# Transformer block over image and text tokens with routed gated experts

A Trainium2 kernel in raw Bass, and a series of changes to it. Each change is traced through the code, then its result is given.

The kernel takes 32 sequences in eight groups of four through one block: token quantisation and patch embedding, layer norm, attention, a second norm, a three-way router and gated expert layers. Each engine runs its own program: group 0, a `Fori` over groups 1 to 6 (on SP 1 to 5, then group 6), then group 7. PE multiplies and transposes into eight PSUM banks, ACT evacuates banks and computes `Exp` and `Tanh`, DVE does the splits, norms, gates and combines, Pool adds the value bias and forms inverse deviations, and SP moves data. The tables `among` (13 attention steps) and `between` (24 expert steps) place work for this group, the next and the previous one into the same loops. Order between engines comes from semaphores, most of them wrapped in `Count`, whose `wait` asks for `g * per + k`.

## The inputs

The reference program's inputs, by name, type and shape:

~~~text
x: float32 [32, 3, 84, 84]
x_txt: int32 [32, 128]
L0_tok_conv_w: float32 [192, 3, 16, 16]
L0_tok_conv_b: float32 [192]
L0_tok_pos_table: float32 [1024, 192]
L0_txt_weight: float32 [50257, 192]
L0_attn_Wq: float32 [192, 192]
L0_attn_bq: float32 [192]
L0_attn_Wk: float32 [192, 192]
L0_attn_bk: float32 [192]
L0_attn_Wv: float32 [192, 192]
L0_attn_bv: float32 [192]
L0_attn_alphas: float32 [12, 6]
L0_ffn_shared_gate: float32 [192, 384]
L0_ffn_shared_up: float32 [192, 384]
L0_ffn_shared_down: float32 [384, 192]
L0_ffn_routed_gate: float32 [3, 192, 384]
L0_ffn_routed_up: float32 [3, 192, 384]
L0_ffn_routed_down: float32 [3, 384, 192]
L0_ffn_router_w: float32 [192, 3]
L0_ffn_routing_bias: float32 [3]
~~~

## The kernel

This version passes the check below. Parts that the changes do not touch are left out, as marked.

~~~python
from contextlib import ExitStack
import concourse.bass as bass
from concourse import mybir
ALU = mybir.AluOpType
ACT = mybir.ActivationFunctionType
F32 = mybir.dt.float32
F32R = mybir.dt.float32r
BF16 = mybir.dt.bfloat16
I32 = mybir.dt.int32
AX = mybir.AxisListType.X
P = 128
B = 32
NB = 4
G = B // NB
TXT = 128
IMG = 25
S = TXT + IMG
PAD = 160
COLS = NB * PAD
T = NB + 1
D = 192
HEADS = 12
HD = D // HEADS
QUADS = HEADS // 4
KCONV = 6
QKC = 2 * D // P
E = 4
CH = 3
EC = E * CH
HALF = COLS // 2
NORD = 6
LEVELS = 1024.0
QMIN, QMAX = -127.0, 126.0
ROUND = 12582912.0
EPS = 1e-5
C_QK, C_V, C_R, C_GU = 0, 2 * D, 3 * D, 3 * D + 4
WCOLS = 3664
WPIECE = WCOLS // 8
PROD_Q = [0, 1, 0, 1, 2, 0]
PROD_K = [0, 1, 1, 0, 0, 2]
# ... lines 41 to 44 left out
    def __init__(self, handle, per):
        self.handle, self.per = handle, per
    def wait(self, eng, g, k=None):
        eng.wait_ge(self.handle, g * self.per + (self.per if k is None else k))
def build(nc, a):
    ctx = ExitStack()
    with ctx:
        def sb(name, shape, dt=F32):
            return ctx.enter_context(nc.sbuf_tensor(name, shape, dt))
        def sem(name):
            return ctx.enter_context(nc.semaphore(name))
        def count(name, per):
            return Count(sem(name), per)
        ps = ctx.enter_context(nc.psum_tensor("ps", [P, 8, 512], F32))
        w_hi = sb("w_hi", [P, 2, WCOLS], F32R)
        w_lo = sb("w_lo", [P, 2, WCOLS], F32R)
        w_down = sb("w_down", [P, EC, D])
        w_conv = sb("w_conv", [P, KCONV, D])
        ident = sb("ident", [P, P])
# ... lines 64 to 75 left out
        stats = sb("stats", [P, 2, T, 6])
        mv = sb("mv", [P, 2, T, 2])
        var_eps = sb("var_eps", [P, 2, T])
        rstd = sb("rstd", [P, 2, T])
# ... lines 80 to 82 left out
        x2t = sb("x2t", [P, 3, COLS], F32R)
        qk_parts = sb("qk_parts", [P, QKC, 3, COLS], BF16)
        q_stack = sb("q_stack", [P, HEADS, COLS], BF16)
        k_stack = sb("k_stack", [P, HEADS, COLS], BF16)
        v_txt = sb("v_txt", [P, NB, HEADS, 32])
        v_img = sb("v_img", [P, NB, QUADS, 32])
        pick = sb("pick", [P, NB, 32])
        mx = sb("mx", [P, P])
        NM = NB * HEADS + NB * QUADS
        neg_max = sb("neg_max", [NM, 2, P], BF16)
        hid = sb("hid", [P, EC, COLS])
        flat = hid[:].rearrange("p e c -> p (e c)")
        prob_t = [flat[:, i * 4 * S:(i + 1) * 4 * S].rearrange("p (h c) -> p h c", h=4) for i in range(2)]
        prob_i = [flat[:, (8 + i) * S:(9 + i) * S] for i in range(2)]
        pos_in = flat[:, 3700:3700 + D]
        CT0 = EC // 2 * COLS - NB * QUADS * P
        ctxt = flat[:, CT0:CT0 + NB * QUADS * P].rearrange("p (b t c) -> p b t c", b=NB, t=QUADS)
        w_stage = [flat[:, i * 2 * WPIECE:(i + 1) * 2 * WPIECE].rearrange("p (k c) -> p k c", k=2) for i in range(4)]
        qk_rest_txt = sb("qk_rest_txt", [P, NB, TXT])
        qk_rest_img = sb("qk_rest_img", [P, NB, IMG])
        ctxi = sb("ctxi", [P, QUADS, P])
        rsum = sb("rsum", [P, HEADS])
        th = sb("th", [P, 2, HALF])
        hg = sb("hg", [P, 2, HALF])
        rt = sb("rt", [P, 8, T, 3])
        logits = sb("logits", [4, T * P])
        alpha_t = flat[0:NORD, 4580:4580 + HEADS]
        cheb = flat[0:NORD, 4600:4600 + NORD * S]
        q_tab = flat[0:HEADS, 5600:5600 + 3 * NORD * PAD // 2].bitcast(BF16).rearrange("h (n c) -> h n c", c=PAD)
        q_tab_rest = h2[0:HEADS].rearrange("h t d -> h (t d)")[:, 0:NORD * S]
        w_loaded = [sem(f"w_loaded{i}") for i in range(4)]
        w_high, w_split = sem("w_high"), sem("w_split")
        small_loaded, late_loaded, down_loaded, consts_ready, tab_ready, tab_stored = (sem(n) for n in ("small_loaded", "late_loaded", "down_loaded", "consts_ready", "tab_ready", "tab_stored"))
        tab_loaded, tab_mm, tab_part, tables_in, k_tail_in, pos_ready = sem("tab_loaded"), sem("tab_mm"), sem("tab_part"), sem("tables_in"), sem("k_tail_in"), sem("pos_ready")
        ids_in, patches_in, emb_in = count("ids_in", 16), count("patches_in", 16), count("emb_in", 16 * NB)
        conv_done = count("conv_done", 1)
        quant, img_tokens = count("quant", 1), count("img_tokens", 1)
        q_a, q_b, clear_done, eps_ready, passed = count("q_a", 1), count("q_b", 1), sem("clear_done"), sem("eps_ready"), sem("passed")
        ln_stat, ln_mv, ln_eps, rstd_ready = ([count(f"{n}{k}", T) for k in (1, 2)] for n in ("ln_stat", "ln_mv", "ln_eps", "rstd_ready"))
        tok_kept, v_biased = count("tok_kept", 1), count("v_biased", 1)
        xn1_normed = count("xn1_normed", T)
        xn1_done, x1t_done, x1_high, x1_split = count("xn1_done", T), count("x1t_done", T), count("x1_high", T), count("x1_split", T)
        xn2_done, x2t_done, x2_high, x2_split = count("xn2_done", T), count("x2t_done", T), count("x2_high", T), count("x2_split", T)
        qk_done, qk_high, qk_sub, qk_mid, qk_low = (count(n, 2 * QKC) for n in ("qk_done", "qk_high", "qk_sub", "qk_mid", "qk_low"))
        nm_stored = count("nm_stored", 16 * 3)
        parts_stored, stacks_in = count("parts_stored", 16 * 4), count("stacks_in", 16 * 9)
        v_mm, v_all_done, v_txt_done, v_img_mm, v_img_done = count("v_mm", NB + 1), count("v_all_done", 1), count("v_txt_done", NB), count("v_img_mm", 1), count("v_img_done", 1)
# ... lines 130 to 133 left out
        ct_done, ct_recip, ct_norm, added = count("ct_done", T), count("ct_recip", T), count("ct_norm", T), count("added", T)
        r_copied, r_turned = count("r_copied", 1), count("r_turned", 1)
        r_mm, r_z, r_exp, r_step, gates_ready = count("r_mm", 1), count("r_z", 1), count("r_exp", 1), count("r_step", 8), count("gates_ready", 1)
        gu_done, tanh_done, hg_done, hid_done = count("gu_done", 4 * EC), count("tanh_done", 2 * EC), count("hg_done", 2 * EC), count("hid_done", 2 * EC)
        down_done, comb_done, out_stored = count("down_done", E * T), count("comb_done", E * T), count("out_stored", 16 * (1 + NB))
        parts_d = nc.dram_tensor("parts_scratch", (2, 3, D, COLS), BF16).ap()
        nm_d = nc.dram_tensor("neg_max_scratch", (2, NB, HEADS, S), BF16).ap()
        qtab_d = nc.dram_tensor("qtab_scratch", (3, NORD, HEADS, NB, PAD), BF16).ap()
        QK_BANK = [7, 6]
        GU_BANKS = [(0, 1), (3, 4), (2, 5)]
        V_BANK = [6, 4, 6, 3]
        CTX_BANK = [6, 6, 6, 6, 7]
        X2_BANK = [7, 7, 7, 7, 6]
        X1_BANK = [6, 7, 6, 7, 6]
        def between(j):
            return {0: [("ctx", 4)], 1: [("norm1", 2)], 2: [("x1", 0), ("norm1", 3)], 3: [("x1", 1), ("norm1", 4)], 4: [("x1", 2), ("norm2", 3)],
                    5: [("x1", 3), ("norm2", 4)], 6: [("x1", 4)], 7: [("x2", 3)], 8: [("x2", 4)],
                    9: [("qk", 0), ("qk", 1)], 10: [("qk", 2), ("qk", 3)], 11: [("qk", 4), ("qk", 5)],
                    13: [("router", 0)], 15: [("logits", 0), ("gates", 0)], 16: [("gates", 1)], 17: [("gates", 2)],
                    18: [("gates", 3)], 19: [("gates", 4)], 20: [("gates", 5)]}.get(j, [])
        NORMED_EARLY = 2
        def among(s):
            return {0: [("quant", 1)], 1: [("quant", 2)], 2: [("stat", 0), ("stat", 1)], 3: [("stat", 2), ("stat", 3)],
                    4: [("ctx", 0)], 5: [("stat", 4)], 6: [("norm2", 0)] + [("mv", t) for t in range(T)],
                    7: [("x2", 0), ("ctx", 1)], 8: [("norm1", 0)],
                    9: [("norm2", 1), ("norm1", 1)], 10: [("ctx", 2)], 11: [("x2", 1)],
                    12: [("norm2", 2), ("unit", E * T - 2), ("x2", 2), ("unit", E * T - 1), ("ctx", 3)]}.get(s, [])
        FIRST = 2 * T
        WITH_VALUES = FIRST + 4
        SLOT = [1, 3, 5, 9]
        def unit(u, tail=False):
            v = u % FIRST
            if u < FIRST:
                bank = 6 + v % 2
            elif tail:
                bank = 2 + v % 2
            else:
                bank = 2 if u < WITH_VALUES - 1 else 7 if u < WITH_VALUES + len(SLOT) else 5 if u == E * T - 2 else 2
            return v // 2, v % 2 + 2 * (u // FIRST), bank
        def unit_after(s):
            return [WITH_VALUES + i for i in range(len(SLOT)) if SLOT[i] == s]
        PV_BANK = [5, 2]
        out_g = a["out"].rearrange("(g b) s d -> g b s d", b=NB)
        def qk_source(i):
            if i % 2 == 0:
                return ps[:, QK_BANK[i % 2], 0:NB * TXT].rearrange("p (b c) -> p b c", b=NB)
            return ps[:, QK_BANK[i % 2], 0:NB * 32].rearrange("p (b c) -> p b c", b=NB)[:, :, 0:IMG]
        def qk_part(i, k):
            c = slice(0, TXT) if i % 2 == 0 else slice(TXT, S)
            return qk_parts[:, i // 2, k].rearrange("p (b c) -> p b c", b=NB)[:, :, c]
        def qk_rest_of(i):
            return qk_rest_txt[:] if i % 2 == 0 else qk_rest_img[:]
        def pass_waits(eng):
            eng.sem_inc(passed, 1)
        block = ctx.enter_context(nc.Block())
        @block.sync
        def _(sp):
# ... lines 191 to 198 left out
            SHARES = [(0, 0, P, 0, 0), (1, 0, D - P, 0, P), (1, D - P, P, 1, 0), (2, 0, P, 1, 2 * P - D)]
            def load_product(stack, qk, i, parts):
                sp.dma_start(stack[HD * i:HD * (i + len(parts))].rearrange("r h c -> r (h c)"),
                             parts_d[qk, parts[0]:parts[-1] + 1].rearrange("s (d h) c -> (s d) (h c)", d=HD)
                             ).then_inc(stacks_in.handle, 16)
# ... lines 204 to 236 left out
            def store_out(n):
                comb_done.wait(sp, n, FIRST + 2 * NB)
                pass_waits(sp)
                sp.dma_start(out_g[n, :, IMG:S, :].rearrange("b s d -> s b d"), h2[:, 0:NB, :]
                             ).then_inc(out_stored.handle, 16)
                comb_done.wait(sp, n)
                pass_waits(sp)
                for b in range(NB):
                    sp.dma_start(out_g[n, b, 0:IMG, :], h2[32 * b:32 * b + IMG, NB, :]
                                 ).then_inc(out_stored.handle, 16)
# ... lines 247 to 276 left out
            def group(g, first=False, left=2):
                load_neg_max(g)
                if left > 1:
                    load_tokens(g + 2)
                if not first:
                    store_out(g - 1)
                if left:
                    exchange(g + 1)
# ... lines 285 to 293 left out
        def _(pool):
# ... lines 295 to 309 left out
            def add_v_bias(n):
                tok_kept.wait(pool, n)
                nc.gpsimd.tensor_tensor(h1[:], h1[:], v_bias[:].unsqueeze(1).broadcast_to([P, T, D]), ALU.add
                                        ).then_inc(v_biased.handle, 1)
            def inv_std(n, k, t0, t1):
                ln_mv[k].wait(pool, n, t1)
                nc.gpsimd.tensor_tensor(var_eps[:, k, t0:t1], mv[:, k, t0:t1, 1], eps[:, t0:t1], ALU.add
                                        ).then_inc(ln_eps[k].handle, t1 - t0)
                ln_eps[k].wait(pool, n, t1)
                nc.gpsimd.tensor_tensor(rstd[:, k, t0:t1], var_eps[:, k, t0:t1], minus_half[:, t0:t1], ALU.pow
                                        ).then_inc(rstd_ready[k].handle, t1 - t0)
            def low_parts(n):
                for i in range(2 * QKC):
                    qk_mid.wait(pool, n, i + 1)
                    nc.gpsimd.tensor_tensor(qk_part(i, 2), qk_rest_of(i), qk_part(i, 1), ALU.subtract
                                            ).then_inc(qk_low.handle, 1)
# ... lines 326 to 329 left out
            def group(g, left=1):
                if left:
                    gather(g + 1)
                add_v_bias(g)
                inv_std(g, 1, 0, 1)
                if left:
                    inv_std(g + 1, 0, 0, T)
                inv_std(g, 1, 1, 2)
                inv_std(g, 1, 2, 3)
                inv_std(g, 1, 3, T)
                if left:
                    low_parts(g + 1)
# ... lines 342 to 346 left out
        def _(act):
            def high_x(n, t, done, high, xt, bank):
                done.wait(act, n, t + 1)
                nc.scalar.activation(xt[:, 0:2, P * t:P * (t + 1)],
                                     ps[:, bank, 0:2 * P].rearrange("p (k c) -> p k c", k=2), ACT.Copy
                                     ).then_inc(high.handle, 1)
            def twice(n, t):
                xn1_normed.wait(act, n, t + 1)
                nc.scalar.activation(xn[0][:, t, D:2 * P], xn[0][:, t, P:D], ACT.Copy).then_inc(xn1_done.handle, 1)
            def keep_tokens(n):
                if not (isinstance(n, int) and n == 0):
                    comb_done.wait(act, n - 1, FIRST - 1)
                quant.wait(act, n)
                img_tokens.wait(act, n)
                nc.scalar.activation(h1[:], tok[:], ACT.Copy).then_inc(tok_kept.handle, 1)
            def high_qk(n, i):
                if i == 0:
                    parts_stored.wait(act, n, 0)
                qk_done.wait(act, n, i + 1)
                nc.scalar.activation(qk_part(i, 0), qk_source(i), ACT.Identity, bias=qk_bias[:, i // 2:i // 2 + 1]
                                     ).then_inc(qk_high.handle, 1)
# ... lines 368 to 376 left out
            def copy_logits(g):
                r_mm.wait(act, g)
                nc.scalar.activation(logits[:, 0:NB * TXT], ps[0:4, 6, 0:NB * TXT], ACT.Copy)
                nc.scalar.activation(logits[:, NB * TXT:T * P], ps[0:4, 7, 0:P], ACT.Copy).then_inc(r_copied.handle, 1)
            def router_exp(g):
                r_z.wait(act, g)
                nc.scalar.activation(rt[:, 1], rt[:, 0], ACT.Exp, scale=-1.0).then_inc(r_exp.handle, 1)
            def tanh(g, j):
                gu_done.wait(act, g, 2 * j + 1)
                if j >= 2:
                    hg_done.wait(act, g, j - 1)
                nc.scalar.activation(th[:, j % 2], ps[:, GU_BANKS[j % 3][0], 0:HALF], ACT.Tanh, scale=0.5
                                     ).then_inc(tanh_done.handle, 1)
            def neg_high(g):
                mt_done.wait(act, g)
                nc.scalar.activation(neg_max[:, 0], ps[0:NM, 5, 0:P], ACT.Copy, scale=-1.0
                                     ).then_inc(nm_high.handle, 1)
            def high_weights(i):
                act.wait_ge(w_loaded[i % 4], 16 * (i // 4 + 1))
                nc.scalar.activation(w_hi[:, :, WPIECE * i:WPIECE * (i + 1)], w_stage[i % 4], ACT.Copy
                                     ).then_inc(w_high, 1)
# ... lines 398 to 409 left out
            def values(g, batches):
                for b in batches:
                    v_mm.wait(act, g, b + 2)
                    nc.scalar.activation(v_txt[:, b, :, 0:HD], ps[:, V_BANK[b], 0:D].rearrange("p (h d) -> p h d", d=HD), ACT.Copy
                                         ).then_inc(v_txt_done.handle, 1)
            def img_values(g):
                added.wait(act, g, 0)
                v_mm.wait(act, g, 1)
                nc.scalar.activation(v_all, ps[:, 7, 0:D], ACT.Copy).then_inc(v_all_done.handle, 1)
            def group(g, first=False, left=1):
                keep_tokens(g)
                img_values(g)
                values(g, [0, 1])
                neg_high(g)
                values(g, [2, 3])
                if first:
                    act.wait_ge(w_split, 8)
                for s in range(NB * QUADS + 1):
                    if s < NB * QUADS:
                        exps(g, s)
                    for what, t in among(s):
                        if what == "x2":
                            high_x(g, t, x2t_done, x2_high, x2t, X2_BANK[t])
                if left:
                    for t in range(NORMED_EARLY):
                        twice(g + 1, t)
                for j in range(2 * EC):
                    tanh(g, j)
                    for what, i in between(j - 1):
                        if what == "norm1" and left:
                            twice(g + 1, i)
                    for what, i in between(j):
                        if what == "x2":
                            high_x(g, i, x2t_done, x2_high, x2t, X2_BANK[i])
                        if what == "router":
                            copy_logits(g)
                        if what == "logits":
                            router_exp(g)
                        if what == "x1" and left:
                            high_x(g + 1, i, x1t_done, x1_high, x1t, X1_BANK[i])
                        if what == "qk" and left:
                            high_qk(g + 1, i)
            group(0, first=True)
            with act.Fori(1, G - 1) as g:
                group(g)
            group(G - 1, left=0)
        @block.vector
        def _(dve):
            v = nc.vector
            def quantise(n, step):
                e = tok[:, 0:NB]
                if step == 0:
                    emb_in.wait(dve, n)
                    v.tensor_scalar(e, e, LEVELS, QMIN, ALU.mult, ALU.max).then_inc(q_a.handle, 1)
                if step == 1:
                    q_a.wait(dve, n)
                    v.tensor_scalar(e, e, QMAX, ROUND, ALU.min, ALU.add).then_inc(q_b.handle, 1)
                if step == 2:
                    q_b.wait(dve, n)
                    v.tensor_scalar(e, e, ROUND, 1.0 / LEVELS, ALU.subtract, ALU.mult).then_inc(quant.handle, 1)
                if step == 3:
                    conv_done.wait(dve, n)
                    if not (isinstance(n, int) and n == 0):
                        tok_kept.wait(dve, n - 1)
                    v.tensor_tensor(tok[:, NB], ps[:, 4, 0:D], pos_bias[:], ALU.add).then_inc(img_tokens.handle, 1)
            def stat(n, k, t, src):
                v.bn_stats(stats[:, k, t], src[:, t]).then_inc(ln_stat[k].handle, 1)
            def mean_var(n, k, t):
                ln_stat[k].wait(dve, n, t + 1)
                pass_waits(dve)
                v.bn_aggr(mv[:, k, t], stats[:, k, t]).then_inc(ln_mv[k].handle, 1)
            def norm(n, k, t, src, done):
                rstd_ready[k].wait(dve, n, t + 1)
                if not (isinstance(n, int) and n == 0):
                    (x2t_done if k else x1t_done).wait(dve, n - 1, t + 1)
                m, r = mv[:, k, t, 0:1], rstd[:, k, t:t + 1]
                ins = v.tensor_scalar(xn[k][:, t, 0:D], src[:, t], m, r, ALU.subtract, ALU.mult)
                if k:
                    ins = v.tensor_scalar(xn[k][:, t, D:2 * P], src[:, t, P:D], m, r, ALU.subtract, ALU.mult)
                ins.then_inc(done.handle, 1)
            def split_x(n, t, high, split, xt, bank):
                high.wait(dve, n, t + 1)
                src, c = ps[:, bank, 0:2 * P], slice(P * t, P * (t + 1))
                v.tensor_tensor(xt[:, 2, c], src[:, 0:P], xt[:, 0, c].bitcast(F32), ALU.subtract)
                v.tensor_tensor(xt[64:P, 1, c], src[64:P, P:2 * P], xt[64:P, 1, c].bitcast(F32), ALU.subtract
                                ).then_inc(split.handle, 1)
            def split_qk(n, i):
                qk_high.wait(dve, n, i + 1)
                if i >= 2:
                    qk_low.wait(dve, n, i - 1)
                v.scalar_tensor_tensor(qk_rest_of(i), qk_source(i), qk_bias[:, i // 2:i // 2 + 1], qk_part(i, 0),
                                       ALU.add, ALU.subtract).then_inc(qk_sub.handle, 1)
                qk_sub.wait(dve, n, i + 1)
                v.tensor_copy(qk_part(i, 1), qk_rest_of(i)).then_inc(qk_mid.handle, 1)
            def values(g):
                v_img_mm.wait(dve, g)
                v.tensor_copy(v_img[:, :, :, 0:HD], ps[:, 7, 0:D].rearrange("p (b t d) -> p b t d", b=NB, d=HD)
                              ).then_inc(v_img_done.handle, 1)
# ... lines 508 to 515 left out
            def neg_low(g):
                nm_high.wait(dve, g)
                v.scalar_tensor_tensor(neg_max[:, 1], ps[0:NM, 5, 0:P], -1.0, neg_max[:, 0],
                                       ALU.mult, ALU.subtract).then_inc(nm_done.handle, 1)
            def copy_ctx(g, s):
                b, t, bank = s // QUADS, s % QUADS, PV_BANK[s % 2]
                pv_done.wait(dve, g, s + 1)
                v.tensor_copy(ctxt[:, b, t], ps[:, bank, 0:TXT])
                v.tensor_copy(ctxi[:, t, 32 * b:32 * b + IMG], ps[:, bank, TXT:S]).then_inc(pv_copied.handle, 1)
            def add_ctx(g, t):
# ... lines 526 to 529 left out
                v.tensor_tensor(ctx_n[:].rearrange("p (h d) -> p h d", d=HD), c[:, :, 0:HD],
                                rsum[:].unsqueeze(2).broadcast_to([P, HEADS, HD]), ALU.mult
                                ).then_inc(ct_norm.handle, 1)
                ct_norm.wait(dve, g, t + 1)
                if t == 0:
                    v_biased.wait(dve, g)
                v.tensor_tensor(h1[:, t], ctx_n[:], h1[:, t], ALU.add).then_inc(added.handle, 1)
                added.wait(dve, g, t + 1)
                stat(g, 1, t, h1)
                mean_var(g, 1, t)
            def gates(g, k):
                z, e, p, keep, w, tmp = rt[:, 0], rt[:, 1], rt[:, 2], rt[:, 3], rt[:, 4], rt[:, 5]
                if k == 0:
                    r_turned.wait(dve, g)
                    v.tensor_tensor(z, ps[:, 6, 0:4 * T].rearrange("p (t e) -> p t e", e=4)[:, :, 0:3], r_bias[:], ALU.add
                                    ).then_inc(r_z.handle, 1)
                if k == 1:
                    r_exp.wait(dve, g)
                    v.tensor_scalar(e, e, 1.0, None, ALU.add).then_inc(r_step.handle, 1)
                    r_step.wait(dve, g, 1)
                    v.reciprocal(p, e).then_inc(r_step.handle, 1)
                if k == 2:
                    r_step.wait(dve, g, 2)
                    v.tensor_tensor(tmp[:, :, 0], p[:, :, 0], p[:, :, 1], ALU.is_ge)
                    v.tensor_tensor(tmp[:, :, 1], p[:, :, 0], p[:, :, 2], ALU.is_ge)
                    v.tensor_tensor(tmp[:, :, 2], p[:, :, 1], p[:, :, 2], ALU.is_ge).then_inc(r_step.handle, 1)
                if k == 3:
                    r_step.wait(dve, g, 3)
                    v.tensor_tensor(keep[:, :, 0], tmp[:, :, 0], tmp[:, :, 1], ALU.max)
                    v.tensor_tensor(keep[:, :, 2], tmp[:, :, 1], tmp[:, :, 2], ALU.min)
                    v.tensor_scalar(rt[:, 6, :, 0], tmp[:, :, 0], -1.0, 1.0, ALU.mult, ALU.add).then_inc(r_step.handle, 1)
                    r_step.wait(dve, g, 4)
                    v.tensor_tensor(keep[:, :, 1], rt[:, 6, :, 0], tmp[:, :, 2], ALU.max)
                    v.tensor_scalar(keep[:, :, 2], keep[:, :, 2], -1.0, 1.0, ALU.mult, ALU.add).then_inc(r_step.handle, 1)
                if k == 4:
                    r_step.wait(dve, g, 5)
                    v.tensor_tensor(w, keep, p, ALU.mult).then_inc(r_step.handle, 1)
                    r_step.wait(dve, g, 6)
                    v.tensor_reduce(rt[:, 6, :, 1], w, AX, ALU.add).then_inc(r_step.handle, 1)
                if k == 5:
                    r_step.wait(dve, g, 7)
                    v.reciprocal(rt[:, 6, :, 2], rt[:, 6, :, 1]).then_inc(r_step.handle, 1)
                    r_step.wait(dve, g, 8)
                    v.scalar_tensor_tensor(rt[:, 7], w, 0.5, rt[:, 6, :, 2].unsqueeze(2).broadcast_to([P, T, 3]),
                                           ALU.mult, ALU.mult).then_inc(gates_ready.handle, 1)
            def hidden(g, j):
                hf, ec = j // EC, j % EC
                bg, bu = GU_BANKS[j % 3]
                tanh_done.wait(dve, g, j + 1)
                v.scalar_tensor_tensor(hg[:, j % 2], th[:, j % 2], 1.0, ps[:, bg, 0:HALF], ALU.add, ALU.mult
                                       ).then_inc(hg_done.handle, 1)
                hg_done.wait(dve, g, j + 1)
                gu_done.wait(dve, g, 2 * j + 2)
                v.tensor_tensor(hid[:, ec, HALF * hf:HALF * (hf + 1)], hg[:, j % 2], ps[:, bu, 0:HALF], ALU.mult
                                ).then_inc(hid_done.handle, 1)
            def combine(n, u, tail=False):
                t, e, bank = unit(u, tail)
                if u == 0:
                    out_stored.wait(dve, n, 0)
                down_done.wait(dve, n, u + 1)
                if e:
                    comb_done.wait(dve, n, u)
                v.scalar_tensor_tensor(h2[:, t], ps[:, bank, 0:D], rt[:, 7, t, e - 1:e] if e else 0.5,
                                       h2[:, t] if e else h1[:, t], ALU.mult, ALU.add).then_inc(comb_done.handle, 1)
            def low_weights(i):
                dve.wait_ge(w_high, i + 1)
                c = slice(WPIECE * i, WPIECE * (i + 1))
                v.tensor_tensor(w_lo[:, :, c], w_stage[i % 4], w_hi[:, :, c].bitcast(F32), ALU.subtract
                                ).then_inc(w_split, 1)
            v.memset(q_tab[:, :, S:PAD], 0.0)
            v.memset(q_stack[BIAS0:P].rearrange("p h (b c) -> p (h b) c", c=PAD)[:, :, S:PAD], 0.0)
            v.memset(qk_parts[:].rearrange("p t s (b c) -> p (t s b) c", c=PAD)[:, :, S:PAD], 0.0)
            dve.wait_ge(tab_mm, 1)
            tab = ps[0:HEADS, 6:8, 0:NORD * S // 2].rearrange("h k (n c) -> h k n c", c=S)
            part = [q_tab[:, NORD * i:NORD * (i + 1), 0:S].rearrange("h (k n) c -> h k n c", k=2) for i in range(3)]
            rest = q_tab_rest.rearrange("h (k n c) -> h k n c", k=2, c=S)
            v.tensor_copy(part[0], tab).then_inc(tab_part, 1)
# ... lines 607 to 612 left out
            dve.wait_ge(small_loaded, 16 * 5)
            v.tensor_tensor(pos_bias[:], pos_bias[:], pos_in, ALU.add).then_inc(pos_ready, 1)
            dve.wait_ge(pos_ready, 1)
            for k in range(4):
# ... lines 617 to 619 left out
            for t in range(T):
                stat(0, 0, t, tok)
            for t in range(T):
                mean_var(0, 0, t)
# ... lines 624 to 644 left out
            def group(g, first=False, left=1):
                if not first:
                    combine(g - 1, 0)
                for s in range(NB * QUADS):
                    maxima(g, s)
                    if not first and s < FIRST - 1:
                        combine(g - 1, s + 1)
                neg_low(g)
                values(g)
                if first:
                    for i in range(4, 8):
                        low_weights(i)
                for i in range(4):
                    if left and i == 2:
                        quantise(g + 1, 3)
                    if not first:
                        combine(g - 1, FIRST + i)
                if left:
                    quantise(g + 1, 0)
                def event(what, i):
                    if what == "ctx":
                        add_ctx(g, i)
                    if what == "norm2":
                        norm(g, 1, i, h1, xn2_done)
                    if what == "x2":
                        split_x(g, i, x2_high, x2_split, x2t, X2_BANK[i])
                    if what == "gates":
                        gates(g, i)
                    if what == "unit" and not first:
                        combine(g - 1, i)
                    if left:
                        if what == "quant":
                            quantise(g + 1, i)
                        if what == "stat":
                            if i == 0:
                                quant.wait(dve, g + 1)
                                img_tokens.wait(dve, g + 1)
                            stat(g + 1, 0, i, tok)
                        if what == "mv":
                            mean_var(g + 1, 0, i)
                        if what == "norm1":
                            norm(g + 1, 0, i, tok, xn1_normed)
                        if what == "x1":
                            split_x(g + 1, i, x1_high, x1_split, x1t, X1_BANK[i])
                        if what == "qk":
                            split_qk(g + 1, i)
                for s in range(NB * QUADS + 1):
                    if not first:
                        for u in unit_after(s):
                            combine(g - 1, u)
                    if s:
                        copy_ctx(g, s - 1)
                    for what, i in among(s):
                        event(what, i)
                for j in range(2 * EC):
                    hidden(g, j)
                    for what, i in between(j):
                        event(what, i)
            group(0, first=True)
            with dve.Fori(1, G - 1) as g:
                group(g)
            group(G - 1, left=0)
            for u in range(E * T):
                combine(G - 1, u, tail=True)
        @block.tensor
        def _(pe):
            mm = nc.tensor.matmul
            def split_mm(out, w, x, lhs_is_x):
                passes = ((w_hi, 0, 0), (w_hi, 0, 2), (w_lo, 0, 0), (w_hi, 1, 1), (w_lo, 1, 1))
                for i, (wt, wk, xk) in enumerate(passes):
                    l, r = wt[:, wk, w], x(xk)
                    if lhs_is_x:
                        l, r = r, l
                    ins = mm(out, l, r, start=(i == 0), stop=(i == 4))
                return ins
            def conv(n):
                patches_in.wait(pe, n)
                for c in range(KCONV):
                    ins = mm(ps[:, 4, 0:D], patches[:, c], w_conv[:, c], start=(c == 0), stop=(c == KCONV - 1))
                ins.then_inc(conv_done.handle, 1)
            def turn(n, t, x, xn_done, done, bank):
                xn_done.wait(pe, n, t + 1)
                nc.tensor.transpose(ps[:, bank, 0:P], x[:, t, 0:P], ident[:])
                nc.tensor.transpose(ps[:, bank, P:2 * P], x[:, t, P:2 * P], ident[:]).then_inc(done.handle, 1)
            def turn_x1(n, t):
                if t >= 2:
                    x1_split.wait(pe, n, t - 1)
                turn(n, t, xn[0], xn1_done, x1t_done, X1_BANK[t])
# ... lines 733 to 739 left out
            def values_all(g):
                img = slice(NB * TXT, T * P)
                split_mm(ps[:, 7, 0:D], slice(C_V, C_V + D), lambda k: x1t[:, k, img], True).then_inc(v_mm.handle, 1)
            def values(g, b):
                if b == 2:
                    v_txt_done.wait(pe, g, 1)
                split_mm(ps[:, V_BANK[b], 0:D], slice(C_V, C_V + D), lambda k: x1t[:, k, P * b:P * (b + 1)], True
                         ).then_inc(v_mm.handle, 1)
# ... lines 748 to 765 left out
            def scores_by_query(g, s):
                if s >= 2:
                    max_done.wait(pe, g, s - 1)
                scores(q_stack, k_stack, slice(0, MAX0), s // QUADS, s % QUADS, 2 * (s % 2), s1_done)
            def scores_by_key(g, s):
                if s % QUADS == 0:
                    nm_in[s // QUADS].wait(pe, g)
                if s >= 2:
                    exp_done.wait(pe, g, s - 1)
                scores(k_stack, q_stack, slice(0, P), s // QUADS, s % QUADS, 3 * (s % 2), s2_done)
# ... lines 776 to 779 left out
                if s >= 2:
                    pv_copied.wait(pe, g, s - 1)
                for i in range(4):
                    mm(ps[32 * i:32 * i + 32, bank, 0:S], v_txt[:, b, 4 * t + i], prob_t[s % 2][:, i],
                       start=True, stop=False)
                for i in range(4):
                    q = slice(32 * i, 32 * i + 32)
                    ins = mm(ps[q, bank, 0:S], v_img[q, b, t], prob_i[s % 2][q], start=False, stop=True)
                ins.then_inc(pv_done.handle, 1)
            def turn_ctx(g, t):
                pv_copied.wait(pe, g, QUADS * min(t + 1, NB))
                if t == NB:
                    x2_split.wait(pe, g, 3)
                elif t:
                    added.wait(pe, g, t)
                for k in range(QUADS):
                    src = ctxt[:, t, k] if t < NB else ctxi[:, k]
                    ins = nc.tensor.transpose(ps[:, CTX_BANK[t], P * k:P * (k + 1)], src, ident[:])
                ins.then_inc(ct_done.handle, 1)
            def turn_x2(g, t, first, left):
                if 0 < t < 3:
                    x2_split.wait(pe, g, t)
                if t < 3 and not first:
                    comb_done.wait(pe, g - 1, WITH_VALUES + len([s for s in SLOT if s < [7, 11, 12][t]]))
                if t >= 3 and left:
                    x1_split.wait(pe, g + 1, t + 1)
                turn(g, t, xn[1], xn2_done, x2t_done, X2_BANK[t])
            def router(g, left):
                x2_split.wait(pe, g)
                if left:
                    qk_sub.wait(pe, g + 1)
                for bank, c in ((6, slice(0, NB * TXT)), (7, slice(NB * TXT, T * P))):
                    ins = split_mm(ps[0:4, bank, 0:c.stop - c.start], slice(C_R, C_R + 4), lambda k: x2t[:, k, c], False)
                ins.then_inc(r_mm.handle, 1)
            def turn_logits(g):
                r_copied.wait(pe, g)
                pass_waits(pe)
                for t in range(T):
                    ins = nc.tensor.transpose(ps[:, 6, 4 * t:4 * t + 4], logits[:, P * t:P * (t + 1)], ident[0:4, 0:4])
                ins.then_inc(r_turned.handle, 1)
            def gate_up(g, j):
                hf, ec = j // EC, j % EC
                if j == 0:
                    x2_split.wait(pe, g, 3)
                if j == EC:
                    x2_split.wait(pe, g)
                if j >= 3:
                    hid_done.wait(pe, g, j - 2)
                for k in range(2):
                    c = C_GU + 2 * P * ec + P * k
                    split_mm(ps[:, GU_BANKS[j % 3][k], 0:HALF], slice(c, c + P),
                             lambda x: x2t[:, x, HALF * hf:HALF * (hf + 1)], False).then_inc(gu_done.handle, 1)
            def down(n, u, tail=False):
                t, e, bank = unit(u, tail)
                if u == 0:
                    hid_done.wait(pe, n, EC + EC // 2)
                if u == FIRST:
                    hid_done.wait(pe, n)
                if u >= 2:
                    comb_done.wait(pe, n, u if u > FIRST and u != WITH_VALUES - 1 and not tail else u - 1)
                for c in range(CH):
                    ins = mm(ps[:, bank, 0:D], hid[:, CH * e + c, P * t:P * (t + 1)], w_down[:, CH * e + c],
                             start=(c == 0), stop=(c == CH - 1))
                ins.then_inc(down_done.handle, 1)
# ... lines 844 to 859 left out
            def group(g, first=False, left=1):
                if not first:
# ... lines 862 to 864 left out
                    down(g - 1, 1)
                    hid_done.wait(pe, g - 1)
                stacks_in.wait(pe, g)
                for s in range(NB * QUADS):
# ... lines 869 to 873 left out
                    if not first and s == 10:
                        comb_done.wait(pe, g - 1, FIRST)
                    if s == 10:
                        values_all(g)
# ... lines 878 to 896 left out
                v_txt_done.wait(pe, g)
                def event(what, i):
                    if what == "ctx":
                        turn_ctx(g, i)
                    if what == "x2":
                        turn_x2(g, i, first, left)
                    if what == "router":
                        router(g, left)
                    if what == "logits":
                        turn_logits(g)
                    if what == "unit" and not first:
                        pv_copied.wait(pe, g, NB * QUADS - (i < E * T - 1))
                        down(g - 1, i)
                    if left:
                        if what == "x1":
                            if i < 2:
                                added.wait(pe, g, i + 4)
                            turn_x1(g + 1, i)
                        if what == "qk":
                            if i == 0:
                                x1_split.wait(pe, g + 1)
                            if i < 2:
                                x2_split.wait(pe, g, i + 4)
                            qk(g + 1, i)
                for s in range(NB * QUADS + 1):
# ... lines 922 to 928 left out
                    if s == 2 and not first:
                        comb_done.wait(pe, g - 1, WITH_VALUES)
                    if s:
                        context(g, s - 1)
                    for what, i in among(s):
                        event(what, i)
                if first:
                    pe.wait_ge(w_split, 8)
                    pe.wait_ge(down_loaded, 16)
                for j in range(2 * EC):
                    if j == 2 and not first:
                        comb_done.wait(pe, g - 1)
                    gate_up(g, j)
                    for what, i in between(j):
                        event(what, i)
            group(0, first=True)
            with pe.Fori(1, G - 1) as g:
# ... lines 946 to 949 left out
def chebyshev_tables():
    import numpy as np
    def orders(x):
        t = [np.ones_like(x), x]
        while len(t) < NORD:
            t.append(2 * x * t[-1] - t[-2])
        return np.stack(t)
# ... lines 957 to 965 left out
def kernel(**inputs):
# ... lines 967 to 1032 left out
    aps = {k: nc.dram_tensor("in_" + k, x.shape, mybir.dt.from_np(x.dtype), kind="ExternalInput").ap() for k, x in arrays.items()}
    aps["out"] = nc.dram_tensor("out", (B, S, D), F32, kind="ExternalOutput").ap()
# ... lines 1035 to 1038 left out
~~~

## The check

Each version is built for the chip and then run in the instruction-level simulator with its race detector on. The run must end, and the outputs must be finite and agree with the reference within bounds. A version can fail by a data race (a PSUM bank conflict among them), a semaphore race, a deadlock, NaN or inf, wrong values, a read of memory that it has not written, or a refusal by the build. The simulator fills memory that was never written with NaN and refuses most reads of bytes that still belong to an earlier tile.

## Change 1, to the kernel above

~~~diff
--- before.py
+++ after.py
@@ -103,7 +103,7 @@
         ctxi = sb("ctxi", [P, QUADS, P])
         rsum = sb("rsum", [P, HEADS])
         th = sb("th", [P, 2, HALF])
-        hg = sb("hg", [P, 2, HALF])
+        hg = sb("hg", [P, 3, HALF])
         rt = sb("rt", [P, 8, T, 3])
         logits = sb("logits", [4, T * P])
         alpha_t = flat[0:NORD, 4580:4580 + HEADS]
@@ -154,9 +154,9 @@
         NORMED_EARLY = 2
         def among(s):
             return {0: [("quant", 1)], 1: [("quant", 2)], 2: [("stat", 0), ("stat", 1)], 3: [("stat", 2), ("stat", 3)],
-                    4: [("ctx", 0)], 5: [("stat", 4)], 6: [("norm2", 0)] + [("mv", t) for t in range(T)],
-                    7: [("x2", 0), ("ctx", 1)], 8: [("norm1", 0)],
-                    9: [("norm2", 1), ("norm1", 1)], 10: [("ctx", 2)], 11: [("x2", 1)],
+                    4: [("ctx", 0), ("stat", 4)], 5: [("mv", t) for t in range(T)],
+                    6: [("norm2", 0)], 7: [("x2", 0), ("ctx", 1)], 8: [("norm1", 0)],
+                    9: [("norm2", 1), ("norm1", 1)], 10: [("x2", 1), ("ctx", 2)],
                     12: [("norm2", 2), ("unit", E * T - 2), ("x2", 2), ("unit", E * T - 1), ("ctx", 3)]}.get(s, [])
         FIRST = 2 * T
         WITH_VALUES = FIRST + 4
@@ -572,15 +572,17 @@
                     r_step.wait(dve, g, 8)
                     v.scalar_tensor_tensor(rt[:, 7], w, 0.5, rt[:, 6, :, 2].unsqueeze(2).broadcast_to([P, T, 3]),
                                            ALU.mult, ALU.mult).then_inc(gates_ready.handle, 1)
+            def gated(g, j):
+                if j >= 3:
+                    hid_done.wait(dve, g, j - 2)
+                tanh_done.wait(dve, g, j + 1)
+                v.scalar_tensor_tensor(hg[:, j % 3], th[:, j % 2], 1.0, ps[:, GU_BANKS[j % 3][0], 0:HALF], ALU.add, ALU.mult
+                                       ).then_inc(hg_done.handle, 1)
             def hidden(g, j):
                 hf, ec = j // EC, j % EC
-                bg, bu = GU_BANKS[j % 3]
-                tanh_done.wait(dve, g, j + 1)
-                v.scalar_tensor_tensor(hg[:, j % 2], th[:, j % 2], 1.0, ps[:, bg, 0:HALF], ALU.add, ALU.mult
-                                       ).then_inc(hg_done.handle, 1)
                 hg_done.wait(dve, g, j + 1)
                 gu_done.wait(dve, g, 2 * j + 2)
-                v.tensor_tensor(hid[:, ec, HALF * hf:HALF * (hf + 1)], hg[:, j % 2], ps[:, bu, 0:HALF], ALU.mult
+                v.tensor_tensor(hid[:, ec, HALF * hf:HALF * (hf + 1)], hg[:, j % 3], ps[:, GU_BANKS[j % 3][1], 0:HALF], ALU.mult
                                 ).then_inc(hid_done.handle, 1)
             def combine(n, u, tail=False):
                 t, e, bank = unit(u, tail)
@@ -696,10 +698,13 @@
                         copy_ctx(g, s - 1)
                     for what, i in among(s):
                         event(what, i)
-                for j in range(2 * EC):
-                    hidden(g, j)
-                    for what, i in between(j):
-                        event(what, i)
+                for j in range(2 * EC + 1):
+                    if j < 2 * EC:
+                        gated(g, j)
+                    if j:
+                        hidden(g, j - 1)
+                        for what, i in between(j - 1):
+                            event(what, i)
             group(0, first=True)
             with dve.Fori(1, G - 1) as g:
                 group(g)
~~~

The change gives `hg` a third slot, splits `gated` out of `hidden` and issues it one step ahead of `between`, and moves several `among` events to earlier steps. Two things are to be checked: whether each `hg` slot has been read by `hidden` before `gated` rewrites it, and whether ACT can reach `tanh(g, j)`, past `router_exp` and its `r_z` wait, before DVE issues the events of `between(j - 1)`.

`gated(g, j)` writes `hg[:, j % 3]`, and the last reader of that slot is `hidden(g, j - 3)`. For `j >= 3` the line `hid_done.wait(dve, g, j - 2)` comes first, so in group 0 the increments of `hidden` 0 to j - 3 have arrived. For `gated(0, 16)` that is 14, given by `hidden(0, 13)`. Each slot in group 0 has been read before its rewrite.

On ACT, `tanh(0, 15)` brings `tanh_done` to 16. The `logits` event of `between(15)` then calls `router_exp`, which stops at `r_z.wait(act, g)` for a count of 1. In group 0 only `gates(0, 0)`, a DVE event of `between(15)`, increments `r_z`. DVE's pass j = 16 issues `gated(0, 16)` ahead of `hidden(0, 15)` and `between(15)`, and it waits for `tanh_done` at 17. That increment belongs to `tanh(0, 16)`, which ACT issues after `router_exp`.

So ACT waits for `gates(0, 0)`, which stands behind `gated(0, 16)`, which waits for ACT. `hid_done` stays at 15, and PE stops in `gate_up(0, 18)`, which needs 16. The engines are deadlocked.

Verdict: it deadlocks.

Result: the version deadlocked.

~~~text
DeadlockException: Deadlock detected!
simulate(): machine quiescent with 42 timeline(s) still parked — deadlock:
  core 0 I-170: parked on SemWait { wait: SyncWait { sync_type: semaphore, id: 164, ant_name: Some("nm_high"), wait_mode: sem_ge_reg, wait_value: None, wait_reg: Some("SP_tmp_167") }, receive_overhead_ns: 0 }
  core 0 I-1761: parked on SemWait { wait: SyncWait { sync_type: semaphore, id: 186, ant_name: Some("tanh_done"), wait_mode: sem_ge_imm, wait_value: Some(17), wait_reg: None }, receive_overhead_ns: 7 }
  core 0 I-1763: parked on DeviceAcquire { device: Engine { engine: DVE, component: WAIT_STAGE }, role: OTHER, parts: DeviceParts { mask: 65535, mode: 0 } }
  core 0 I-3795: parked on DeviceAcquire { device: Engine { engine: PE, component: WAIT_STAGE }, role: OTHER, parts: DeviceParts { mask: 65535, mode: 0 } }
[cut]
~~~

## Change 2, to the kernel above

~~~diff
--- before.py
+++ after.py
@@ -154,13 +154,13 @@
         NORMED_EARLY = 2
         def among(s):
             return {0: [("quant", 1)], 1: [("quant", 2)], 2: [("stat", 0), ("stat", 1)], 3: [("stat", 2), ("stat", 3)],
-                    4: [("ctx", 0)], 5: [("stat", 4)], 6: [("norm2", 0)] + [("mv", t) for t in range(T)],
-                    7: [("x2", 0), ("ctx", 1)], 8: [("norm1", 0)],
-                    9: [("norm2", 1), ("norm1", 1)], 10: [("ctx", 2)], 11: [("x2", 1)],
+                    4: [("ctx", 0), ("stat", 4)], 5: [("mv", t) for t in range(T)],
+                    6: [("norm2", 0)], 7: [("x2", 0), ("ctx", 1)], 8: [("norm1", 0)],
+                    9: [("norm2", 1), ("norm1", 1)], 10: [("x2", 1), ("ctx", 2)],
                     12: [("norm2", 2), ("unit", E * T - 2), ("x2", 2), ("unit", E * T - 1), ("ctx", 3)]}.get(s, [])
         FIRST = 2 * T
         WITH_VALUES = FIRST + 4
-        SLOT = [1, 3, 5, 9]
+        SLOT = [1, 2, 5, 9]
         def unit(u, tail=False):
             v = u % FIRST
             if u < FIRST:
@@ -572,15 +572,15 @@
                     r_step.wait(dve, g, 8)
                     v.scalar_tensor_tensor(rt[:, 7], w, 0.5, rt[:, 6, :, 2].unsqueeze(2).broadcast_to([P, T, 3]),
                                            ALU.mult, ALU.mult).then_inc(gates_ready.handle, 1)
+            def gated(g, j):
+                tanh_done.wait(dve, g, j + 1)
+                v.scalar_tensor_tensor(hg[:, j % 2], th[:, j % 2], 1.0, ps[:, GU_BANKS[j % 3][0], 0:HALF], ALU.add, ALU.mult
+                                       ).then_inc(hg_done.handle, 1)
             def hidden(g, j):
                 hf, ec = j // EC, j % EC
-                bg, bu = GU_BANKS[j % 3]
-                tanh_done.wait(dve, g, j + 1)
-                v.scalar_tensor_tensor(hg[:, j % 2], th[:, j % 2], 1.0, ps[:, bg, 0:HALF], ALU.add, ALU.mult
-                                       ).then_inc(hg_done.handle, 1)
                 hg_done.wait(dve, g, j + 1)
                 gu_done.wait(dve, g, 2 * j + 2)
-                v.tensor_tensor(hid[:, ec, HALF * hf:HALF * (hf + 1)], hg[:, j % 2], ps[:, bu, 0:HALF], ALU.mult
+                v.tensor_tensor(hid[:, ec, HALF * hf:HALF * (hf + 1)], hg[:, j % 2], ps[:, GU_BANKS[j % 3][1], 0:HALF], ALU.mult
                                 ).then_inc(hid_done.handle, 1)
             def combine(n, u, tail=False):
                 t, e, bank = unit(u, tail)
@@ -696,10 +696,13 @@
                         copy_ctx(g, s - 1)
                     for what, i in among(s):
                         event(what, i)
-                for j in range(2 * EC):
-                    hidden(g, j)
-                    for what, i in between(j):
-                        event(what, i)
+                for j in range(2 * EC + 1):
+                    if j < 2 * EC:
+                        gated(g, j)
+                    if j:
+                        hidden(g, j - 1)
+                        for what, i in between(j - 1):
+                            event(what, i)
             group(0, first=True)
             with dve.Fori(1, G - 1) as g:
                 group(g)
@@ -800,7 +803,7 @@
                 if 0 < t < 3:
                     x2_split.wait(pe, g, t)
                 if t < 3 and not first:
-                    comb_done.wait(pe, g - 1, WITH_VALUES + len([s for s in SLOT if s < [7, 11, 12][t]]))
+                    comb_done.wait(pe, g - 1, WITH_VALUES + len([s for s in SLOT if s < [7, 10, 12][t]]))
                 if t >= 3 and left:
                     x1_split.wait(pe, g + 1, t + 1)
                 turn(g, t, xn[1], xn2_done, x2t_done, X2_BANK[t])
~~~

The change issues `gated` one step ahead of `hidden` with two `hg` slots, moves several `among` events to earlier steps, and sets the second `SLOT` entry to 2. Two things are to be checked: whether `tanh_done` can reach the count `gated` awaits before DVE issues the preceding `between` events, `r_z` among them, and whether `hidden` has read each `hg` slot before `gated` rewrites it.

`gated(0, 16)` waits for `tanh_done` at 17, and DVE issues it ahead of `between(15)`, where `gates(0, 0)` gives the only `r_z` increment of group 0. On ACT, `tanh(0, 16)` follows `router_exp`, which the `logits` event calls and `r_z.wait(act, g)` holds. Step 16 would lock both engines, but the fault below comes at step 6 and is met first.

`hidden(0, 4)` reads `hg[:, 0]`, and `gated(0, 6)` writes `hg[:, 0]` after waiting for `tanh_done` at 7. Behind `tanh(0, 6)` stand `hg_done` at 5, from `gated(0, 4)`, and `gate_up(0, 6)`, which waited for `hid_done` at 4, from `hidden(0, 3)`. ACT also passed `twice(1, 4)`, fed by the `norm1` 4 event of `between(3)`, which DVE issues before `gated(0, 5)` and `hidden(0, 4)`.

No wait covers the read in `hidden(0, 4)`, so the write races with it. The Trainium skill's PSUM page calls VectorE's queue strict FIFO, and four VectorE instructions of `split_x` and `norm` lie between the two; that order makes harm on the chip unlikely, and what is broken is the detector's rule.

Verdict: it fails with a data race.

Result: the version failed with a data race.

~~~text
RaceCondition: Single-core race (core 0)
WRITE(hg) without proper synchronization with prior op READ(hg) which is DVE instruction #187, but this WRITE is only synchronized with DVE instructions through #185.
Prior Instruction I-1646 : DVE TensorTensor wait:S[gu_done]>=10 out=[dt.float32@hid_set+2560:[[7680, 128], [1, 320]]] in=[dt.float32@hg_set:[[640, 128], [1, 320]], dt.float32@ps_set+2048:[[4096, 128], [1, 320]]] op=AluOpType.mult  update:S[hid_done]++1
[cut]
~~~

## Change 3, to the kernel above

~~~diff
--- before.py
+++ after.py
@@ -160,7 +160,7 @@
                     12: [("norm2", 2), ("unit", E * T - 2), ("x2", 2), ("unit", E * T - 1), ("ctx", 3)]}.get(s, [])
         FIRST = 2 * T
         WITH_VALUES = FIRST + 4
-        SLOT = [1, 3, 5, 9]
+        SLOT = [1, 2, 5, 9]
         def unit(u, tail=False):
             v = u % FIRST
             if u < FIRST:
@@ -800,7 +800,7 @@
                 if 0 < t < 3:
                     x2_split.wait(pe, g, t)
                 if t < 3 and not first:
-                    comb_done.wait(pe, g - 1, WITH_VALUES + len([s for s in SLOT if s < [7, 11, 12][t]]))
+                    comb_done.wait(pe, g - 1, WITH_VALUES + len([s for s in SLOT if s < [7, 10, 12][t]]))
                 if t >= 3 and left:
                     x1_split.wait(pe, g + 1, t + 1)
                 turn(g, t, xn[1], xn2_done, x2t_done, X2_BANK[t])
~~~

The change moves the second `SLOT` entry from step 3 to step 2 and replaces 11 by 10 in the list from which `turn_x2` counts combined units. Two things are to be checked: whether the `comb_done` count in `turn_x2` covers every unit held in bank 7 before each transpose there, and whether `down` and `combine` for unit `WITH_VALUES + 1` can both complete at step 2.

In `unit`, the odd units below 10 and units 13 to 17 use bank 7, which `X2_BANK` also gives to x2 0 through 3. `unit_after` now yields 14, 15, 16 and 17 at steps 1, 2, 5 and 9. At step 7, `turn_x2(g, 0)` counts the entries below 7, which are 1, 2 and 5, and waits for 14 + 3 = 17, so units up to 16 are combined. At step 11, t = 1 counts four entries below 10 and waits for 18, and t = 2 at step 12 also waits for 18. That covers unit 17, which DVE combines at step 9. Every unit issued into bank 7 has been read.

`down` for unit 15 waits for `comb_done` at 15, and so for unit 14's read of bank 7. DVE issues `combine` of unit 14 at step 1. `combine` of unit 15 waits for `down_done` at 16 and `comb_done` at 15. In step 2 it precedes `copy_ctx(g, 1)`, whose second `pv_copied` PE first needs in `context(g, 3)`, at step 4. PE's own wait at `s == 2` asks for 14, and units 0 to 13 are combined before the loop. No circle forms.

Verdict: it passes the check.

Result: the version passed the check.

## Change 4, to the kernel above

~~~diff
--- before.py
+++ after.py
@@ -154,9 +154,9 @@
         NORMED_EARLY = 2
         def among(s):
             return {0: [("quant", 1)], 1: [("quant", 2)], 2: [("stat", 0), ("stat", 1)], 3: [("stat", 2), ("stat", 3)],
-                    4: [("ctx", 0)], 5: [("stat", 4)], 6: [("norm2", 0)] + [("mv", t) for t in range(T)],
-                    7: [("x2", 0), ("ctx", 1)], 8: [("norm1", 0)],
-                    9: [("norm2", 1), ("norm1", 1)], 10: [("ctx", 2)], 11: [("x2", 1)],
+                    4: [("ctx", 0), ("stat", 4)], 5: [("mv", t) for t in range(T)],
+                    6: [("norm2", 0)], 7: [("x2", 0), ("ctx", 1)], 8: [("norm1", 0)],
+                    9: [("norm2", 1), ("norm1", 1)], 10: [("x2", 1), ("ctx", 2)],
                     12: [("norm2", 2), ("unit", E * T - 2), ("x2", 2), ("unit", E * T - 1), ("ctx", 3)]}.get(s, [])
         FIRST = 2 * T
         WITH_VALUES = FIRST + 4
~~~

The change moves `stat` 4 and the `mv` events one step earlier, leaves `norm2` 0 alone at step 6, and puts `x2` 1 ahead of `ctx` 2 at step 10. Two things are to be checked: whether `xn2_done` and `comb_done` let `turn_x2(g, 1)` take bank 7 at step 10, and whether the order of `ln_mv` increments still serves `inv_std` and the `norm` calls awaiting `rstd_ready`.

`turn_x2(g, 1)` waits for `x2_split` at 1, `comb_done` at 18 and `xn2_done` at 2. The first comes from `split_x` at DVE's step 7. All four `SLOT` entries lie below 11, so 14 + 4 = 18 includes unit 17, the last of units 13 to 17 that `unit` puts in bank 7, combined at step 9. `norm2` 1 at step 9 gives the second `xn2_done`. All three stand on DVE ahead of step 10, where `split_x` waits for ACT's `x2_high`. PE and DVE both take `x2` 1 before `ctx` 2, so the transpose needs nothing from `add_ctx(g, 2)` and bank 7 is free.

`add_ctx(g, 0)` gives the first `ln_mv[1]` at step 4, and `stat` 4 in that step completes the statistics. The five `mv` events at step 5 give `ln_mv[0]`, and `add_ctx(g, 1)` gives the second `ln_mv[1]` at step 7. Pool's `inv_std` calls ask for 1, then 5, then 2, in that sequence, and wait for no `norm`. `norm2` 0 at step 6, `norm1` 0 at step 8 and `norm2` 1 at step 9 each follow their source, so every `rstd_ready` count arrives.

Verdict: it passes the check.

Result: the version passed the check.

## Change 5, to the kernel above

~~~diff
--- before.py
+++ after.py
@@ -443,7 +443,7 @@
                             high_x(g, i, x2t_done, x2_high, x2t, X2_BANK[i])
                         if what == "router":
                             copy_logits(g)
-                        if what == "logits":
+                        if (what, i) == ("gates", 1):
                             router_exp(g)
                         if what == "x1" and left:
                             high_x(g + 1, i, x1t_done, x1_high, x1t, X1_BANK[i])
~~~

The change moves ACT's call of `router_exp` from the `logits` event after `tanh(g, 15)` to the `("gates", 1)` event after `tanh(g, 16)`. Two things are to be checked: whether `r_exp` still orders the write of `rt[:, 1]` before `gates(g, 1)` reads it, and whether ACT can reach `router_exp` without needing DVE work that follows the `r_exp` wait.

`router_exp` writes `rt[:, 1]` and increments `r_exp` on that activation. `gates(g, 1)` begins with `r_exp.wait(dve, g)`, a count of g + 1, before its `tensor_scalar` touches `e`, the same `rt[:, 1]`. The input `rt[:, 0]` is ordered by `r_z.wait(act, g)`. The event `("gates", 1)` occurs once, in `between(16)`, so each group gives one increment. The write still precedes the read.

Before the call ACT issues `tanh(g, 16)`, which needs `hg_done` at 15, from `hidden(g, 14)`, and `gu_done` at 33. The latter comes from `gate_up(g, 16)`, which waits for `hid_done` at 14, from `hidden(g, 13)`. `r_z` comes from `gates(g, 0)`, issued after `hidden(g, 15)`. Its `r_turned` needs PE's `turn_logits`, and that needs `copy_logits`, which ACT issued after `tanh(g, 13)`. DVE meets the `r_exp` wait only after `hidden(g, 16)`, whose `tanh_done` at 17 comes from `tanh(g, 16)`, ahead of `router_exp`. Whatever the call needs from DVE thus comes from work before the wait, and `tanh(g, 17)` is first needed after it. No circle exists.

Verdict: it passes the check.

Result: the version passed the check.
